# A change to a kernel

A Trainium2 kernel in raw Bass. Each change is traced through the code before it is run; then its result is given, and at the end why.

## The inputs

The reference program's inputs, by name, type and shape:

~~~text
x: float32 [16, 512, 128]
adj: float32 [512, 512]
L0_gnn_node_vec1: float32 [512, 10]
L0_gnn_node_vec2: float32 [10, 512]
L0_gnn_W: float32 [896, 128]
L0_gnn_b: float32 [128]
L1_gnn_W1: float32 [256, 128]
L1_gnn_b1: float32 [256]
L1_gnn_g1: float32 [256]
L1_gnn_be1: float32 [256]
L1_gnn_W2: float32 [128, 256]
L1_gnn_b2: float32 [128]
L1_gnn_g2: float32 [128]
L1_gnn_be2: float32 [128]
L2_gnn_Wg0: float32 [128, 128]
L2_gnn_bg0: float32 [128]
L2_gnn_Wg1: float32 [128, 128]
L2_gnn_bg1: float32 [128]
L2_gnn_Wih: float32 [4, 512, 128]
L2_gnn_Whh: float32 [4, 512, 128]
L2_gnn_bih: float32 [4, 512]
L2_gnn_bhh: float32 [4, 512]
L3_gnn_alpha_train: float32 [512]
L3_gnn_w: float32 [128, 128]
L3_gnn_d: float32 [128]
L3_gnn_fc_in_w: float32 [128, 128]
L3_gnn_fc_in_b: float32 [128]
~~~

## The kernel

This version passes the check below. Parts that the changes do not touch are left out, as marked.

~~~python
from contextlib import ExitStack
from math import comb
import concourse.bass as bass
from concourse import mybir
F32 = mybir.dt.float32
F32R = mybir.dt.float32r
ALU = mybir.AluOpType
ACT = mybir.ActivationFunctionType
AX_X = mybir.AxisListType.X
P = 128
B = 16
N = 512
D = 128
NT = N // P
HID = 256
HT = HID // P
# ... lines 17 to 21 left out
EPS = 1e-5
# ... lines 23 to 26 left out
def need(eng, sem, value):
    if isinstance(value, int) and value <= 0:
        return
    eng.wait_ge(sem, value)
class Chain:
    def __init__(self, eng, sem):
        self.eng, self.sem, self.base, self.n = eng, sem, 0, 0
    def link(self, ins):
        self.n += 1
        ins.then_inc(self.sem, 1)
        self.eng.wait_ge(self.sem, self.base + self.n)
def f32(ap):
    return ap.bitcast(F32)
def program(nc, x_t, adj_n, adj_t, nv1_t, nv2, l0_w, l0_b, w1_t, bn1, w2_t, bn2, wg, bg0, bg1,
# ... lines 41 to 44 left out
    with ExitStack() as whole:
        def sem(name):
            return whole.enter_context(nc.semaphore(name))
        def sb(name, shape, dt=F32):
            return whole.enter_context(nc.sbuf_tensor(name, shape, dt))
        exponent = whole.enter_context(nc.sbuf_tensor("exponent", [P, 8], F32))
        psum = whole.enter_context(nc.psum_tensor("psum", [P, 8, 512], F32))
        banks = [psum[:, i, :] for i in range(8)]
        ident = whole.enter_context(nc.sbuf_tensor("ident", [P, P], F32))
        scale2 = whole.enter_context(nc.sbuf_tensor("scale2", [P, 1], F32))
# ... lines 55 to 61 left out
        row_sums = sb("row_sums", [P, NT])
# ... lines 63 to 67 left out
        xt, x1 = sb("xt", [P, 2, N]), sb("x1", [P, 2, NT, D])
# ... lines 69 to 71 left out
        first_half(nc, sem, psum, banks, ident, exponent, scale2, shift2, x_t, adj_n, adj_t, nv1_t, nv2, l0_w, l0_b,
                   w1_t, bn1, w2_t, bn2, eye, wg, wih_t, whh_t, bih, bhh, adj_h, adj_l, wih_h, wih_l, whh_h, whh_l,
                   wg_h, wg_l, gate_bias, row_sums, x1_dram, o2_dram, raw, xt, x1, small, small_in, steps)
        second_half(nc, sem, psum, wg_parts, banks, ident, exponent, scale2, shift2, adj_h, adj_l, wih_h, wih_l, whh_h, whh_l,
                    wg_h, wg_l, gate_bias, row_sums, x1_dram, o2_dram, x2_dram, raw, xt, x1, small, steps, out)
class Roots:
    def __init__(self, asked, rooted, exponent):
        self.asked, self.rooted, self.exponent, self.base, self.n = asked, rooted, exponent, 0, 0
    def ask(self, dve, ins):
        self.n += 1
        ins.then_inc(self.asked, 1)
        dve.wait_ge(self.rooted, self.base + self.n)
    def answer(self, nc, pool, ap):
        self.n += 1
        pool.wait_ge(self.asked, self.base + self.n)
        nc.gpsimd.tensor_tensor(ap, ap, self.exponent[:, 0:ap.shape[-1]], ALU.pow).then_inc(self.rooted, 1)
def moments(nc, chain, stats, mv, tiles):
    even, odd = stats[:, 0:tiles, 0:3], stats[:, 0:tiles, 3:6]
    nc.vector.tensor_tensor(mv[:, 0, :], even[:, :, 1], odd[:, :, 1], ALU.add)
    nc.vector.tensor_tensor(mv[:, 1, :], even[:, :, 1], odd[:, :, 1], ALU.subtract)
    chain.link(nc.vector.tensor_tensor(mv[:, 2, :], even[:, :, 2], odd[:, :, 2], ALU.add))
    nc.vector.tensor_scalar(mv[:, 0, :], mv[:, 0, :], 0.5, None, ALU.mult)
    nc.vector.tensor_scalar(mv[:, 2, :], mv[:, 2, :], 1.0 / D, EPS, ALU.mult, ALU.add)
    chain.link(nc.vector.scalar_tensor_tensor(out=mv[:, 1, :], in0=mv[:, 1, :], scalar=0.25, in1=mv[:, 1, :],
                                              op0=ALU.mult, op1=ALU.mult))
class Norm:
    def __init__(self, sb, name, tiles):
        self.tiles = tiles
        self.stats, self.mv = sb(name + "_stats", [P, tiles, 6]), sb(name + "_mv", [P, 3, tiles])
        self.rstd, self.shift = sb(name + "_rstd", [P, tiles]), sb(name + "_shift", [P, tiles])
PAIRED = B // 2
# ... lines 103 to 107 left out
def first_half(nc, sem, psum, banks, ident, exponent, scale2, shift2, x_t, adj_n, adj_t, nv1_t, nv2, l0_w, l0_b,
               w1_t, bn1, w2_t, bn2, eye, wg, wih_t, whh_t, bih, bhh, adj_h, adj_l, wih_h, wih_l, whh_h, whh_l,
               wg_h, wg_l, gate_bias, row_sums, x1_dram, o2_dram, raw, xt, x1, small, small_in, steps):
    RANK = nv2.shape[0]
    with ExitStack() as ctx:
        def sb(name, shape, dt=F32):
            return ctx.enter_context(nc.sbuf_tensor(name, shape, dt))
        adjn = sb("adjn", [P, NT, N])
# ... lines 116 to 120 left out
        x1h, x1l = (shared[:, 1, 2 * i:2 * i + 2, :].rearrange("p i (t d) -> p i t d", d=D) for i in range(2))
        ahat_h, ahat_l = shared[:, 2, :, :], shared[:, 3, :, :]
        w1h, w1l = sb("w1h", [P, HID], F32R), sb("w1l", [P, HID], F32R)
        w2 = sb("w2", [P, HT, D])
        bias0 = sb("bias0", [1, D])
        bias_rows, wgs = (rows_bc[:, 2 * i * D:2 * (i + 1) * D].rearrange("p (k d) -> p k d", d=D) for i in range(2))
        bihs, bhhs = sb("bihs", [P, SKIPS, 4]), sb("bhhs", [P, SKIPS, 4])
        bn1s, bn2s = sb("bn1s", [P, 3, HT]), sb("bn2s", [P, 3])
        ones = sb("ones", [P, P])
        coef = sb("coef", [P, 4, NT])
        deg = sb("deg", [P, 4, NT])
        dinv = sb("dinv", [P, NT])
        smax = sb("smax", [P, 4, NT])
        mix = sb("mix", [P, 2, 2, NT, D])
        aggh, aggl = sb("aggh", [P, 2, N], F32R), sb("aggl", [P, 2, N], F32R)
        z = sb("z", [P, HT, B, N])
        nv1s, nv2s = z[0:RANK, 0, 0, :], z[0:RANK, 0, 1, :]
        diag, squares = (z[:, 1, i, :].rearrange("p (t d) -> p t d", d=P) for i in range(2))
# ... lines 139 to 145 left out
        zstats = sb("zstats", [P, HT, B, 6])
        stats, mv = sb("stats", [P, 2 * NT, 6]), sb("mv", [P, 3, 2 * NT])
        rstd, shift = sb("rstd", [P, 2 * NT]), sb("shift", [P, 2 * NT])
        zmv, sc1, sh1 = sb("zmv", [P, HT, 2]), sb("sc1", [P, HT]), sb("sh1", [P, HT])
        act1 = adjn[:].rearrange("p (q h) n -> p q h n", q=2)
        o2 = xt
        ostats, omv = sb("ostats", [P, B, 6]), sb("omv", [P, 2])
        spare = mix[:].rearrange("p q i t d -> p (q i t d)")
# ... lines 154 to 157 left out
        asked, rooted = sem("asked"), sem("rooted")
        exponent_ready, ones_ready = sem("exponent_ready"), sem("ones_ready")
        c_adjn, c_adjt, c_w, c_nv, c_rest, c_again = (sem(k) for k in ("c_adjn", "c_adjt", "c_w", "c_nv", "c_rest", "c_again"))
        c_small, c_an = sem("c_small"), sem("c_an")
        dve1, pe_setup = sem("dve1"), sem("pe_setup")
        logits_ready, max_ready, exp_ready = sem("logits_ready"), sem("max_ready"), sem("exp_ready")
        diag_ready, columns_summed = sem("diag_ready"), sem("columns_summed")
        wmix_ready, wmix_hi, dinv_spread, dinv_squared, ahat_scaled, ahat_ready, ahat_hi, ahat_lo = (
            sem(k) for k in ("wmix_ready", "wmix_hi", "dinv_spread", "dinv_squared", "ahat_scaled", "ahat_ready", "ahat_hi", "ahat_lo"))
        w1_hi, w1_lo, kept_hi, kept_lo = sem("w1_hi"), sem("w1_lo"), sem("kept_hi"), sem("kept_lo")
        weights_ready, bias_spread, bias_ready = sem("weights_ready"), sem("bias_spread"), sem("bias_ready")
        xt_loaded, xt_hi, xt_lo = [sem("xt_loaded0"), sem("xt_loaded1")], sem("xt_hi"), sem("xt_lo")
        prod_done, scaled, mixed, biased = sem("prod_done"), sem("scaled"), sem("mixed"), sem("biased")
        shift_ready = sem("shift_ready")
        x1_ready, x1_hi, x1_lo, x1_stored = sem("x1_ready"), sem("x1_hi"), sem("x1_lo"), [sem("x1_stored0"), sem("x1_stored1")]
# ... lines 173 to 179 stand in the diff
        nat_hi, nat_lo, at_hi, sums_spread = sem("nat_hi"), sem("nat_lo"), sem("at_hi"), sem("sums_spread")
        AGG = banks[6:8]
        def z_banks(q, i):
            return banks[6:8] if q < PAIRED - 2 else banks[2 * i:2 * i + 2]
        KEPT = ([(adj_h[:, t, :], adj_l[:, t, :], adjt[:, t, :]) for t in range(NT)]
                + [(wih_h[:, k, :], wih_l[:, k, :], adjn[:, k, :]) for k in range(SKIPS)]
                + [(whh_h[:, k, :], whh_l[:, k, :], logits[:, k, :]) for k in range(SKIPS - 1)]
                + [(wg_h[:], wg_l[:], wgs[:])])
        def kept_in(q):
            return range(2 * (q - 2), 2 * (q - 1)) if 2 <= q < PAIRED else range(0)
# ... lines 190 to 195 left out
        def tile(ap, i):
            return ap[:, i * P:(i + 1) * P]
        def stores_before(b, par):
            return 8 * (b - par)
        def phase_a(slot):
            for q in range(PAIRED + 2):
                slot(q, q < PAIRED, q + 1 < PAIRED, 1 <= q <= PAIRED, q >= 2)
        @block.sync
        def _(sp):
# ... lines 205 to 208 left out
            sp.dma_start(adjn[:], adj_n).then_inc(c_adjn, 16)
            for dst, src in ((w1raw, w1_t), (w2[:], w2_t), (bn1s[:], bn1), (bn2s[:], bn2), (wgs[:], wg), (bihs[:], bih), (bhhs[:], bhh)):
                sp.dma_start(dst, src).then_inc(c_rest, 16)
            def slot(q, now, more, one, two):
# ... lines 213 to 220 left out
                if one and now:
                    for i in range(2):
                        sp.wait_ge(x1_ready, 2 * q - 1 + i)
                        sp.dma_start(x1_dram[2 * q - 2 + i], x1[:, i, :, :].rearrange("p t d -> p (t d)")).then_inc(x1_stored[i], 16)
                if q == 1:
                    sp.wait_ge(columns_summed, 1)
                    for dst, src in ((adjn[:], wih_t), (logits[:, 0:SKIPS - 1, :], whh_t)):
                        sp.dma_start(dst, src).then_inc(c_again, 16)
            phase_a(slot)
            def spill(b, par):
                sp.wait_ge(o2_kept, b + 1)
                sp.dma_start(o2_dram[b], o2[:, par, :]).then_inc(o2_stored[par], 16)
            sp.wait_ge(kept_lo, len(KEPT))
            sp.dma_start(logits, adj_n).then_inc(c_an, 16)
            for b in range(B - 2):
                spill(b, b % 2)
            for par in range(2):
                sp.wait_ge(x1_stored[par], 16 * (B // 2 - 1))
                sp.wait_ge(o2_stored[par], 16 * (B // 2 - 1))
# ... lines 240 to 242 left out
        def _(pool):
            roots = Roots(asked, rooted, exponent)
            nc.gpsimd.memset(exponent[:], -0.5).then_inc(exponent_ready, 1)
            pool.wait_ge(exponent_ready, 1)
            def split_x(q, i):
                pool.wait_ge(xt_hi, 2 * q + i + 1)
                nc.gpsimd.tensor_tensor(xtl[:, i, :], xt[:, i, :], f32(xth[:, i, :]), ALU.subtract).then_inc(xt_lo, 1)
            def add_bias(q, t):
                pool.wait_ge(mixed, NT * q + t + 1)
                m = mix[:, q % 2, :, t, :]
                nc.gpsimd.tensor_tensor(m, m, bias_rows[:], ALU.add).then_inc(biased, 1)
            def split_x1(q, i):
                pool.wait_ge(x1_hi, 2 * q + i + 1)
                nc.gpsimd.tensor_tensor(x1l[:, i, :, :], x1[:, i, :, :], f32(x1h[:, i, :, :]), ALU.subtract).then_inc(x1_lo, 1)
            def square_dinv():
                pool.wait_ge(dinv_spread, 1)
                nc.gpsimd.tensor_tensor(squares, diag, diag, ALU.mult).then_inc(dinv_squared, 1)
            def low_ahat(t):
                pool.wait_ge(ahat_hi, t + 1)
                nc.gpsimd.tensor_tensor(ahat_l[:, t, :], ahat[:, t, :], f32(ahat_h[:, t, :]), ALU.subtract).then_inc(ahat_lo, 1)
            def low_w1():
                pool.wait_ge(w1_hi, 1)
                nc.gpsimd.tensor_tensor(w1l[:], w1raw, f32(w1h[:]), ALU.subtract).then_inc(w1_lo, 1)
            def slot(q, now, more, one, two):
                if q == 1:
                    low_ahat(0)
                    low_ahat(1)
                for t in range(2):
                    if now:
# ... lines 272 to 278 stand in the diff
                if now:
# ... lines 280 to 291 stand in the diff
                    roots.answer(nc, pool, rstd[:])
                if q == PAIRED:
                    nc.gpsimd.tensor_tensor(gate_bias[:], bihs[:], bhhs[:], ALU.add)
            for i in range(2):
                split_x(0, i)
            pool.wait_ge(c_adjt, 16)
            for t in range(NT):
                ins = nc.gpsimd.tensor_tensor(diag[:, t, :], tile(adjt[:, t, :], t), ident[:], ALU.mult)
            ins.then_inc(diag_ready, 1)
            pool.wait_ge(bias_ready, 1)
            phase_a(slot)
            def spread_diagonal(v, column):
                for t in range(NT):
                    ins = nc.gpsimd.tensor_scalar(diags[v][:, t, :], ident[:], column[:, t:t + 1], None, ALU.mult)
                ins.then_inc(cols_ready, 1)
            def less_identity():
                pool.wait_ge(c_an, 16)
                pool.wait_ge(kept_lo, len(KEPT))
                for t in range(NT):
                    nc.gpsimd.tensor_tensor(tile(at[:, t, :], t), tile(at[:, t, :], t), ident[:], ALU.subtract)
                    ins = nc.gpsimd.tensor_tensor(tile(an[:, t, :], t), tile(an[:, t, :], t), ident[:], ALU.subtract)
# ... lines 313 to 317 left out
            def low_t(t):
                pool.wait_ge(at_hi, t + 1)
                nc.gpsimd.tensor_tensor(at_l[:, t, :], at[:, t, :], f32(at_h[:, t, :]), ALU.subtract)
# ... lines 321 to 323 left out
            pool.wait_ge(x1_ready, B)
            spread_diagonal(0, row_sums)
            roots.answer(nc, pool, sc1[:])
# ... lines 327 to 346 left out
            roots.answer(nc, pool, scale2[:])
        @block.scalar
        def _(act):
            act.dma_start(ident[:], eye).then_inc(c_w, 16)
            act.dma_start(wraw[:], l0_w).then_inc(c_w, 16)
            act.dma_start(bias0[:], l0_b).then_inc(c_w, 16)
            act.dma_start(adjt, adj_t).then_inc(c_adjt, 16)
            def split_x(q, i):
                act.wait_ge(xt_loaded[i], 16 * (q + 1))
                need(act, prod_done, NT * q)
                nc.scalar.copy(xth[:, i, :], xt[:, i, :]).then_inc(xt_hi, 1)
            def relu_logits(t):
                act.wait_ge(pe_setup, t + 1)
                nc.scalar.activation(logits[:, t, :], banks[4 + t][:], ACT.Relu).then_inc(logits_ready, 1)
            def exp_logits(t):
                act.wait_ge(max_ready, t + 1)
                nc.scalar.activation(logits[:, t, :], logits[:, t, :], ACT.Exp, bias=smax[:, 1, t:t + 1],
                                     accum_out=smax[:, 2, t:t + 1]).then_inc(exp_ready, 1)
            def sum_columns(tiles):
# ... lines 366 to 368 left out
                for t in tiles:
                    ins = nc.scalar.activation(logits[:, t, :], adjt[:, t, :], ACT.Identity, accum_out=deg[:, 0, t:t + 1])
# ... lines 371 to 374 left out
            nc.scalar.copy(wmix_h[:], wmix).then_inc(wmix_hi, 1)
            for i in range(2):
                split_x(0, i)
            relu_logits(1)
            relu_logits(2)
            exp_logits(0)
# ... lines 381 to 395 stand in the diff
                    need(act, x1_stored[i], 16 * q)
                    need(act, x1_lo, 2 * q - 1 + i)
                for t in tiles:
                    k = NT * i + t
                    ins = nc.scalar.activation(x1[:, i, t, :], mix[:, q % 2, i, t, :], ACT.Identity,
                                               scale=rstd[:, k:k + 1], bias=shift[:, k:k + 1])
# ... lines 402 to 408 stand in the diff
                act.wait_ge(agg_done, 2 * q + i + 1)
                need(act, z_done, HT * (2 * q - 1 + i))
                nc.scalar.copy(aggh[:, i, :], AGG[i][:]).then_inc(agg_hi, 1)
            def keep_z(q, i):
                b = 2 * q + i
                for h in range(HT):
                    act.wait_ge(z_done, HT * b + h + 1)
                    nc.scalar.copy(z[:, h, b, :], z_banks(q, i)[h][:]).then_inc(z_kept, 1)
            def split_ahat():
                act.wait_ge(ahat_ready, 1)
                for t in range(NT):
                    nc.scalar.copy(ahat_h[:, t, :], ahat[:, t, :]).then_inc(ahat_hi, 1)
            def split_kept(n):
                if n == NT:
                    act.wait_ge(c_again, 32)
                high, low, whole = KEPT[n]
                nc.scalar.copy(high, whole).then_inc(kept_hi, 1)
            def slot(q, now, more, one, two):
                if now:
# ... lines 428 to 430 left out
                if one and q > 1:
                    norm(q - 1, 0, range(NT))
                if now:
                    scale_first(q, 1)
                if q == 0:
                    sum_columns((2, 3))
                if q == 1:
                    norm(0, 0, range(NT))
# ... lines 439 to 450 stand in the diff
                    keep_z(q - 2, 1)
                if one and now:
# ... lines 453 to 458 stand in the diff
                if q == 1:
                    act.wait_ge(c_rest, 16 * 7)
                    nc.scalar.copy(w1h[:], w1raw).then_inc(w1_hi, 1)
                for n in kept_in(q):
                    split_kept(n)
                if one:
# ... lines 465 to 471 left out
            def relu(b, par):
                need(act, o2_done, b - 1)
                for h in range(HT):
                    nc.scalar.activation(act1[:, par, h, :], z[:, h, b, :], ACT.Relu,
                                         bias=sh1[:, h:h + 1], scale=sc1[:, h:h + 1]).then_inc(r_ready, 1)
            def keep_spread(v):
                act.wait_ge(k_bc, v + 1)
                if v == 0:
                    nc.scalar.copy(rows_bc[:], banks[2][:]).then_inc(rates_spread, 1)
                else:
                    nc.scalar.copy(rates_bc, banks[3][:]).then_inc(rates_spread, 1)
            def high_n(t):
                act.wait_ge(an_ready, 1)
                act.wait_ge(rates_ready, 1)
                nc.scalar.activation(nat_h[:, t, :], an[:, t, :], ACT.Identity, scale=rates[:, t:t + 1]).then_inc(nat_hi, 1)
            def high_t(t):
                act.wait_ge(at_ready, t + 1)
                nc.scalar.copy(at_h[:, t, :], at[:, t, :]).then_inc(at_hi, 1)
            for b in range(B):
# ... lines 491 to 498 left out
        def _(dve):
            chain = Chain(dve, dve1)
            roots = Roots(asked, rooted, exponent)
            nc.vector.memset(ones[:], 1.0).then_inc(ones_ready, 1)
            dve.wait_ge(c_w, 48)
            nc.vector.tensor_tensor(wmix[:, 0, :], wraw[:, 0, :], ident[:], ALU.add)
            nc.vector.tensor_tensor(wmix[:, 1:3, :], wraw[:, 1:3, :], wraw[:, 3:5, :], ALU.add)
            nc.vector.tensor_copy(wmix[:, 3:5, :], wraw[:, 5:7, :]).then_inc(wmix_ready, 1)
            def logits_max(t):
                dve.wait_ge(logits_ready, t + 1)
                chain.link(nc.vector.reduce_max(smax[:, 0, t:t + 1], logits[:, t, :], AX_X))
                nc.vector.tensor_scalar(smax[:, 1, t:t + 1], smax[:, 0, t:t + 1], -1.0, None, ALU.mult).then_inc(max_ready, 1)
            logits_max(0)
            dve.wait_ge(wmix_hi, 1)
# ... lines 513 to 522 stand in the diff
            chain.link(nc.vector.reciprocal(smax[:, 3, :], smax[:, 2, :]))
            chain.link(nc.vector.tensor_tensor(coef[:, 2, :], smax[:, 2, :], smax[:, 3, :], ALU.mult))
            chain.link(nc.vector.tensor_tensor(coef[:, 3, :], coef[:, 2, :], coef[:, 2, :], ALU.mult))
            def ask_dinv():
                dve.wait_ge(diag_ready, 1)
                nc.vector.reduce_sum(deg[:, 1, :], diag, AX_X)
                dve.wait_ge(columns_summed, 1)
# ... lines 530 to 540 stand in the diff
                for t in range(NT):
                    ins = nc.vector.scalar_tensor_tensor(out=ahat[:, t, :], in0=adjt[:, t, :], scalar=dinv[:, t:t + 1],
                                                         in1=banks[7][:], op0=ALU.mult, op1=ALU.mult)
                ins.then_inc(ahat_scaled, 1)
            def ahat_diagonal():
                dve.wait_ge(ahat_scaled, 1)
                dve.wait_ge(dinv_squared, 1)
                nc.vector.tensor_tensor(on_diagonal, on_diagonal, squares, ALU.add).then_inc(ahat_ready, 1)
            def combine(q, t):
                m = mix[:, q % 2, :, t, :]
                dve.wait_ge(scaled, NT * q + t + 1)
                for k in (2, 3, 4):
                    chain.link(nc.vector.scalar_tensor_tensor(out=m, in0=scaled_block(t, k), scalar=coef[:, k - 1, t:t + 1],
                                                              in1=m, op0=ALU.mult, op1=ALU.add))
                nc.vector.tensor_tensor(m, m, scaled_block(t, 0), ALU.add).then_inc(mixed, 1)
# ... lines 556 to 563 stand in the diff
                    dve.wait_ge(biased, NT * q + t + 1)
                    for i in range(2):
                        ins = nc.vector.bn_stats(stats[:, NT * i + t, :], mix[:, q % 2, i, t, :])
                return ins
            def low_agg(q, i):
                dve.wait_ge(agg_hi, 2 * q + i + 1)
                nc.vector.tensor_tensor(aggl[:, i, :], AGG[i][:], f32(aggh[:, i, :]), ALU.subtract).then_inc(agg_lo, 1)
            def shift_of(q):
# ... lines 572 to 577 stand in the diff
                nc.vector.tensor_tensor(low, whole, f32(high), ALU.subtract).then_inc(kept_lo, 1)
            def slot(q, now, more, one, two):
                if now:
                    combine(q, 0)
# ... lines 582 to 593 stand in the diff
                    count_mix(q, (2,))
                if one:
                    low_agg(q - 1, 0)
                if now:
                    need(dve, x1_ready, 2 * q)
                    chain.link(count_mix(q, (NT - 1,)))
                    moments(nc, chain, stats, mv, 2 * NT)
                    nc.vector.tensor_tensor(rstd[:], mv[:, 1, :], mv[:, 2, :], ALU.add).then_inc(asked, 1)
                if q == 0:
                    scale_ahat()
                if two:
# ... lines 605 to 613 stand in the diff
            phase_a(slot)
            roots.base, roots.n = PAIRED + 1, 0
            dve.wait_ge(z_counted, B)
            for h in range(HT):
                ins = nc.vector.bn_aggr(zmv[:, h, :], zstats[:, h, :, :].rearrange("p b s -> p (b s)"))
            chain.link(ins)
            nc.vector.tensor_tensor(sh1[:], zmv[:, :, 0], bn1s[:, 0, :], ALU.add)
            roots.ask(dve, nc.vector.tensor_scalar(sc1[:], zmv[:, :, 1], EPS, None, ALU.add))
            nc.vector.tensor_tensor(sh1[:], bn1s[:, 0, :], sh1[:], ALU.subtract)
            chain.link(nc.vector.tensor_tensor(sc1[:], sc1[:], bn1s[:, 1, :], ALU.mult))
            chain.link(nc.vector.tensor_tensor(sh1[:], sh1[:], sc1[:], ALU.mult))
            nc.vector.tensor_tensor(sh1[:], sh1[:], bn1s[:, 2, :], ALU.add).then_inc(bn1_ready, 1)
# ... lines 626 to 632 stand in the diff
                nc.vector.scalar_tensor_tensor(out=nat_l[:, t, :], in0=an[:, t, :], scalar=rates[:, t:t + 1], in1=f32(nat_h[:, t, :]),
                                               op0=ALU.mult, op1=ALU.subtract).then_inc(nat_lo, 1)
            for b in range(B):
                keep_o2(b, b % 2)
                if 5 <= b < 9:
                    low_n(b - 5)
# ... lines 639 to 645 stand in the diff
            chain.link(nc.vector.tensor_tensor(shift2[:], shift2[:], bn2s[:, 2:3], ALU.add))
        @block.tensor
        def _(pe):
            def keep_busy(times, bank):
                operand = wmix_h[:].rearrange("p k d -> p (k d)")
                for _ in range(times):
                    pe.matmul(banks[bank][:], wmix_h[:, 0, :], operand[:, 0:N], start=True, stop=True)
            pe.wait_ge(ones_ready, 1)
            for _ in range(4):
                pe.matmul(tile(banks[0][:], 0), ones[:], ones[:], start=True, stop=True)
# ... lines 656 to 663 stand in the diff
                    pe.wait_ge(xt_lo, 2 * q + 2)
                need(pe, mixed, NT * q + t - 1)
                first = 3 * (t % 2)
                wh, wl = wmix_h[:].rearrange("p k d -> p (k d)"), wmix_l[:].rearrange("p k d -> p (k d)")
                for i in range(2):
                    x = (tile(xth[:, i, :], t), tile(xtl[:, i, :], t))
# ... lines 670 to 672 left out
            def hidden(q, i):
                if q >= PAIRED - 2:
                    pe.wait_ge(agg_lo, 2 * q + i + 1)
                    pe.wait_ge(mixed, NT * PAIRED)
                    pe.wait_ge(z_kept, HT * (2 * (q - 1) + i + 1))
                elif i == 0:
                    pe.wait_ge(agg_lo, 2 * q + 2)
                else:
                    pe.wait_ge(z_kept, HT * (2 * q + 1))
                for h in range(HT):
                    matmul3(pe, z_banks(q, i)[h][:], (tile(w1h[:], h), tile(w1l[:], h)), (aggh[:, i, :], aggl[:, i, :]),
                            True, True).then_inc(z_done, 1)
            def aggregate(q, i):
                pe.wait_ge(x1_lo, 2 * q + i + 1)
                if q < PAIRED - 1:
                    need(pe, z_kept, HT * 2 * q)
                else:
                    pe.wait_ge(agg_lo, 2 * q - 1 + i)
                for t in range(NT):
                    if q == 0 and i == 0:
                        pe.wait_ge(ahat_lo, t + 1)
                    mm = matmul3(pe, AGG[i][:], (x1h[:, i, t, :], x1l[:, i, t, :]), (ahat_h[:, t, :], ahat_l[:, t, :]),
                                 t == 0, t == NT - 1)
                mm.then_inc(agg_done, 1)
            def slot(q, now, more, one, two):
                if now:
# ... lines 699 to 706 stand in the diff
                    pe.wait_ge(w1_lo, 1)
                if two:
                    hidden(q - 2, 0)
                if now:
                    products(q, 2)
# ... lines 712 to 718 stand in the diff
                    keep_busy(12, 7)
                    pe.wait_ge(dinv_spread, 1)
# ... lines 721 to 727 stand in the diff
                if one:
                    for i in range(2):
                        aggregate(q - 1, i)
            phase_a(slot)
            keep_busy(12, 4)
            def second(b, par):
                need(pe, o2_counted, b - 1)
                for h in range(HT):
                    pe.wait_ge(r_ready, HT * b + h + 1)
                    mm = pe.matmul(banks[par][:], w2[:, h, :], act1[:, par, h, :], start=(h == 0), stop=(h == HT - 1))
                mm.then_inc(o2_done, 1)
            def spread_column(v):
                pe.wait_ge(cols_ready, v + 1)
                for t in range(NT):
# ... lines 742 to 747 stand in the diff
                if b == 1:
                    spread_column(1)
            keep_busy(16, 4)
BABY = 3
POWERS = [1, 2, 3]
KS = STEPS + 1
ROWS = 2 * BABY
def second_half(nc, sem, psum, wg_parts, banks, ident, exponent, scale2, shift2, adj_h, adj_l, wih_h, wih_l, whh_h, whh_l,
                wg_h, wg_l, gate_bias, row_sums, x1_dram, o2_dram, x2_dram, raw, o2_pair, x1_pair, small, steps, out):
    with ExitStack() as ctx:
        def sb(name, shape, dt=F32):
            return ctx.enter_context(nc.sbuf_tensor(name, shape, dt))
# ... lines 760 to 766 left out
        o2 = [o2_pair[:, (B - 1 - j) % 2, :] for j in range(GB)]
        x2 = [x1_pair[:, (B - 1 - j) % 2, :, :] for j in range(GB)]
# ... lines 769 to 780 left out
        with ExitStack() as early:
            def scratch(name, shape, dt=F32):
                return early.enter_context(nc.sbuf_tensor(name, shape, dt))
# ... lines 784 to 814 left out
        def wide_tile(n, t):
            return banks[wide_first(n) + t // 2][:, (t % 2) * 2 * D:(t % 2 + 1) * 2 * D]
# ... lines 817 to 821 left out
        def product_banks(g, j):
            if isinstance(g, int) and g == G - 1:
                return banks[0:2] if j == 1 else banks[2:4]
# ... lines 825 to 839 left out
        lws_ready, bcols_zero, vpad_zero, weff_done, k_chain = (
            sem(k) for k in ("lws_ready", "bcols_zero", "vpad_zero", "weff_done", "k_chain"))
        p_done, p_hi, p_lo = sem("p_done"), sem("p_hi"), sem("p_lo")
        b_done, b_kept, v_kept, f_done, f_kept = (sem(k) for k in ("b_done", "b_kept", "v_kept", "f_done", "f_kept"))
        e_ready, e_hi, bc_done, bc_kept, vt_done, vt_kept, q_done, bias_kept, constants_ready = (
            sem(k) for k in ("e_ready", "e_hi", "bc_done", "bc_kept", "vt_done", "vt_kept", "q_done", "bias_kept", "constants_ready"))
        s = {name: sem(name) for name in (
# ... lines 847 to 852 left out
        front_loaded, x2_stored = ([sem(f"{k}{j}") for j in range(GB)] for k in ("front_loaded", "x2_stored"))
# ... lines 854 to 862 left out
        power_done, power_hi, power_lo = ([sem(f"{k}{j}") for j in range(GB)] for k in ("power_done", "power_hi", "power_lo"))
# ... lines 864 to 866 left out
        out_stored = [sem(f"out_stored{j}") for j in range(GB)]
        GATE_BANK = {0: 0, 2: 1, 1: 2, 3: 3}
        FB = banks[4:6]
        UB = banks[6:8]
        HB = [banks[GATE_BANK[1]], FB[0]]
# ... lines 872 to 874 left out
        def tile(ap, i):
            return ap[:, i * P:(i + 1) * P]
# ... lines 877 to 1031 left out
        def _(sp):
            def backwards(n):
                return n * -1 + (B - 1)
            def prep(g, j):
# ... lines 1036 to 1038 left out
                sp.dma_start(o2[j], o2_dram[b]).then_inc(front_loaded[j], 16)
# ... lines 1040 to 1072 left out
        def _(pool):
            chain = Chain(pool, s["pool_links"])
            def root(norm, asked, shifted, count, tiles=None):
                pool.wait_ge(asked, count)
# ... lines 1077 to 1079 left out
                rstd = norm.rstd[:, tiles]
# ... lines 1081 to 1089 left out
                nc.gpsimd.tensor_tensor(norm.shift[:, tiles], mean, rstd, ALU.mult).then_inc(shifted, 1)
            def power_of(norm, asked, shifted, count, tiles=None):
                pool.wait_ge(asked, count)
                tiles = tiles or slice(0, norm.tiles)
                rstd = norm.rstd[:, tiles]
                chain.link(nc.gpsimd.tensor_tensor(rstd, rstd, exponent[:, 0:rstd.shape[-1]], ALU.pow))
                nc.gpsimd.tensor_tensor(norm.shift[:, tiles], norm.mv[:, 0, tiles], rstd, ALU.mult).then_inc(shifted, 1)
            def turn(g, j):
                (power_of if g == 0 else root)(x2_norm[j], x2_asked, x2_shift, GB * g + j + 1)
            def norm(g, j):
# ... lines 1100 to 1102 left out
                nc.gpsimd.tensor_tensor(low[:], x2[j], f32(high[:]), ALU.subtract).then_inc(x2_lo, 1)
            def x3sum(g, j):
                (power_of if g == G - 1 else root)(x3_norm[j], x3_asked, x3_shift, GB * g + j + 1)
            def x3split(g, j):
# ... lines 1107 to 1109 left out
                nc.gpsimd.tensor_tensor(low[:], x3[:, j, :, :], f32(high[:]), ALU.subtract).then_inc(x3_lo, 1)
# ... lines 1111 to 1125 left out
            def split_e():
                pool.wait_ge(e_hi, 1)
                nc.gpsimd.tensor_tensor(e_l[:], e[:], f32(e_h[:]), ALU.subtract).then_inc(constants_ready, 1)
# ... lines 1129 to 1131 left out
        def _(act):
# ... lines 1133 to 1146 left out
            def evens(g, low):
                act.wait_ge(state_ready, CELLS * g + GB)
                ones, twos = (in1_l, in2_l) if low else (in1_h, in2_h)
# ... lines 1150 to 1155 left out
            def rest(g, low):
                act.wait_ge(state_ready, CELLS * g + GB + 2)
                ones, twos = (in1_l, in2_l) if low else (in1_h, in2_h)
# ... lines 1159 to 1170 left out
            def prep(g, j):
# ... lines 1172 to 1174 left out
                nc.scalar.activation(o2[j], o2[j], ACT.Identity, scale=scale2[:, 0:1], bias=shift2[:, 0:1]).then_inc(normed2, 1)
            def norm(g, j):
# ... lines 1177 to 1182 left out
                nc.scalar.copy(nodes(n)[0][:], x2[j]).then_inc(x2_hi, 1)
            def gather(g, j, conv):
                n = GB * g + j
                act.wait_ge(gathered, conv_of(n, conv))
                nc.scalar.copy(gathers(n)[0], FB[j][:]).then_inc(gat_hi, 1)
# ... lines 1188 to 1193 left out
            def x3split(g, j):
# ... lines 1195 to 1198 left out
                nc.scalar.copy(x3_parts(g, j)[0][:], x3[:, j, :, :]).then_inc(x3_hi, 1)
            def x3t(g, j):
# ... lines 1201 to 1203 left out
                nc.scalar.copy(powers(g, j)[0][0], product_banks(g, j)[j][:]).then_inc(power_hi[j], 1)
            def power(g, j, k):
                act.wait_ge(power_done[j], BABY * g + k + 1)
                nc.scalar.copy(powers(g, j)[0][k], product_banks(g, j)[(j + k) % 2][:]).then_inc(power_hi[j], 1)
            def coefs(g, j, half):
                need(act, inner_done, 2 * g)
                for t in (2 * half, 2 * half + 1):
                    bank = product_banks(g, j)[t % 2]
                    act.wait_ge(coef_done, NT * (GB * g + j) + t + 1)
                    nc.scalar.copy(gh[:, t, j, :], bank[:, 2 * D:3 * D]).then_inc(coef_hi, 1)
            def inner(g, half):
                need(act, giant_done, 2 * g)
                act.wait_ge(inner_summed, 2 * g + half + 1)
                nc.scalar.copy(halves(vh, half), halves(z1, half)).then_inc(inner_hi, 1)
# ... lines 1218 to 1237 left out
            def high(k, t):
                act.wait_ge(p_done, NT * k + t + 1)
                nc.scalar.copy(pow_h[k + 1][:, t, :], product_bank(k, t)[:]).then_inc(p_hi, 1)
            def split_e():
                act.wait_ge(e_ready, 1)
                nc.scalar.copy(e_h[:], e[:]).then_inc(e_hi, 1)
# ... lines 1244 to 1253 left out
        def _(dve):
            chain = Chain(dve, links)
            def cell_step(g, c):
# ... lines 1257 to 1270 left out
                if t < p - 1:
                    nc.vector.tensor_tensor(st_h[:, 0:n], o[:, 0:n], tc[:, 0:n], ALU.mult).then_inc(state_hi, 1)
                    chain.link(nc.vector.tensor_tensor(whole_h[:, 0:n], o[:, 0:n], tc[:, 0:n], ALU.mult))
                    nc.vector.tensor_tensor(st_l[:, 0:n], whole_h[:, 0:n], f32(st_h[:, 0:n]), ALU.subtract).then_inc(state_ready, 1)
# ... lines 1275 to 1277 left out
                for (a, _), (b, dst_h) in zip(outputs(c, o, in1_h, in2_h), outputs(c, tc, in1_h, in2_h)):
                    ins = nc.vector.tensor_tensor(dst_h, a, b, ALU.mult)
                ins.then_inc(state_hi, 1)
                chain.link(nc.vector.tensor_tensor(whole_h[:, 0:n], o[:, 0:n], tc[:, 0:n], ALU.mult))
                for (a, dst_l), (_, dst_h) in zip(outputs(c, whole_h, in1_l, in2_l), outputs(c, whole_h, in1_h, in2_h)):
                    ins = nc.vector.tensor_tensor(dst_l, a, f32(dst_h), ALU.subtract)
                ins.then_inc(state_ready, 1)
            def stats_of(norm, tiles, asked, first=0):
                for i, ap in enumerate(tiles, first):
                    ins = nc.vector.bn_stats(norm.stats[:, i, :], ap)
                ins.then_inc(asked, 1)
            def spread_of(norm, tiles, asked, first=0):
# ... lines 1290 to 1301 left out
                nc.vector.tensor_tensor(norm.rstd[:, columns], gap, var, ALU.add).then_inc(asked, 1)
# ... lines 1303 to 1309 left out
            def gather(g, j, conv):
# ... lines 1311 to 1313 left out
                nc.vector.tensor_tensor(low, FB[j][:], f32(high), ALU.subtract).then_inc(gat_lo, 1)
            def weight0(g, j):
# ... lines 1316 to 1323 left out
                nc.vector.scalar_tensor_tensor(out=flat(low[:]), in0=pre[:, j, :], scalar=0.0, in1=f32(flat(high[:])),
                                               op0=ALU.max, op1=ALU.subtract).then_inc(h1_lo, 1)
# ... lines 1326 to 1335 left out
            def x3t(g, j):
                dve.wait_ge(power_hi[j], BABY * g + 1)
                high, low = powers(g, j)
                nc.vector.tensor_tensor(low[0], product_banks(g, j)[j][:], f32(high[0]), ALU.subtract).then_inc(power_lo[j], 1)
            def power(g, j, k):
                dve.wait_ge(power_hi[j], BABY * g + k + 1)
                high, low = powers(g, j)
                nc.vector.tensor_tensor(low[k], product_banks(g, j)[(j + k) % 2][:], f32(high[k]), ALU.subtract).then_inc(power_lo[j], 1)
            def coefs(g, j, half):
# ... lines 1345 to 1348 left out
                for t in (2 * half, 2 * half + 1):
# ... lines 1350 to 1353 left out
                    nc.vector.tensor_tensor(gl[:, t, j, :], bank[:, 2 * D:3 * D], f32(gh[:, t, j, :]),
                                            ALU.subtract).then_inc(coef_lo, 1)
# ... lines 1356 to 1359 left out
            def inner_low(g, half):
                dve.wait_ge(inner_hi, 2 * g + half + 1)
                nc.vector.tensor_tensor(halves(vl, half), halves(z1, half), f32(halves(vh, half)),
                                        ALU.subtract).then_inc(inner_lo, 1)
# ... lines 1364 to 1366 left out
            def x3low(g, j):
# ... lines 1368 to 1370 left out
                nc.vector.tensor_tensor(low[:], x3[:, j, :, :], f32(high[:]), ALU.subtract).then_inc(x3_lo, 1)
# ... lines 1372 to 1383 left out
            def layer_input(g, j):
                dve.wait_ge(h_hi, GB * g + j + 1)
                nc.vector.scalar_tensor_tensor(out=whole_rows(in1_l)[:, j, :], in0=pre[:, j, :], scalar=0.0, in1=f32(whole_rows(in1_h)[:, j, :]),
                                               op0=ALU.max, op1=ALU.subtract).then_inc(h_ready, 1)
# ... lines 1388 to 1397 left out
            def low(k, t):
                dve.wait_ge(p_hi, NT * k + t + 1)
                nc.vector.tensor_tensor(pow_l[k + 1][:, t, :], product_bank(k, t)[:], f32(pow_h[k + 1][:, t, :]),
                                        ALU.subtract).then_inc(p_lo, 1)
# ... lines 1402 to 1409 left out
            def row_sum():
# ... lines 1411 to 1419 left out
                nc.vector.tensor_tensor(vpad_l[:], vpad[:], f32(vpad_h[:]), ALU.subtract).then_inc(v_kept, 1)
# ... lines 1421 to 1444 left out
            def mix(j):
# ... lines 1446 to 1448 left out
                for k in range(STEPS - j):
                    ek = e[:, k % BABY, k // BABY, :]
                    factor = DT * comb(j + k, k) + (1.0 if j == 0 and k == 0 else 0.0)
                    ins = nc.vector.scalar_tensor_tensor(out=ek, in0=bp[:, j, :], scalar=factor, in1=ek,
# ... lines 1453 to 1476 left out
        def _(pe):
# ... lines 1478 to 1629 left out
            def weff():
                pe.wait_ge(lws_ready, 1)
                pe.matmul(tile(banks[0][:], 0), lws[:], lw[:], start=True, stop=True).then_inc(weff_done, 1)
# ... lines 1633 to 1740 left out
~~~

## The check

Each version is built for the chip and then run in the instruction-level simulator with its race detector on. The run must end, and the outputs must be finite and agree with the reference within bounds. A version can fail by a data race, a semaphore race, a deadlock, NaN or inf, wrong values, a read of memory that it has not written, or a refusal by the build. The simulator fills memory that was never written with NaN and refuses most reads of bytes that still belong to an earlier tile.

## Change 1, to the kernel above

~~~diff
--- before.py
+++ after.py
@@ -173,7 +173,7 @@
         agg_done, agg_hi, agg_lo = sem("agg_done"), sem("agg_hi"), sem("agg_lo")
         z_done, z_kept, z_counted = sem("z_done"), sem("z_kept"), sem("z_counted")
         bn1_ready = sem("bn1_ready")
-        r_ready = sem("r_ready")
+        r_ready, row_summed = sem("r_ready"), sem("row_summed")
         o2_done, o2_kept, o2_counted, o2_stored = sem("o2_done"), sem("o2_kept"), sem("o2_counted"), [sem("o2_stored0"), sem("o2_stored1")]
         k_alpha, rates_ready, cols_ready, k_bc, rates_spread, an_ready, at_ready = (
             sem(k) for k in ("k_alpha", "rates_ready", "cols_ready", "k_bc", "rates_spread", "an_ready", "at_ready"))
@@ -272,7 +272,7 @@
                         add_bias(q, t)
                     if q == 1:
                         low_ahat(2 + t)
-                    if one:
+                    if one and q < PAIRED:
                         split_x1(q - 1, t)
                 if q == 0:
                     roots.answer(nc, pool, dinv[:])
@@ -280,12 +280,12 @@
                     add_bias(q, 2)
                 if more:
                     split_x(q + 1, 0)
-                if q == 0:
-                    square_dinv()
                 if now:
                     add_bias(q, 3)
                 if more:
                     split_x(q + 1, 1)
+                if q == 0:
+                    square_dinv()
                 if q == 1:
                     low_w1()
                 if now:
@@ -381,15 +381,22 @@
             exp_logits(1)
             relu_logits(3)
             exp_logits(2)
+            act.wait_ge(c_adjn, 16)
+            nc.scalar.activation(adjn[:, NT - 1, :], adjn[:, NT - 1, :], ACT.Identity, accum_out=coef[:, 0, NT - 1:NT]).then_inc(row_summed, 1)
             exp_logits(3)
             act.wait_ge(bias_spread, 1)
             for i in range(2):
-                ins = nc.scalar.copy(bias_rows[:, i, :], tile(banks[6][:], 0))
+                ins = nc.scalar.copy(bias_rows[:, i, :], tile(banks[3][:], 0))
             ins.then_inc(bias_ready, 1)
             def scale_first(q, t):
                 act.wait_ge(prod_done, NT * q + t + 1)
                 nc.scalar.activation(mix[:, q % 2, :, t, :], scaled_block(t, 1), ACT.Identity,
                                      scale=coef[:, 0, t:t + 1]).then_inc(scaled, 1)
+            def spread_dinv():
+                act.wait_ge(rooted, 1)
+                for t in range(NT):
+                    ins = nc.scalar.activation(diag[:, t, :], ident[:], ACT.Identity, scale=dinv[:, t:t + 1])
+                ins.then_inc(dinv_spread, 1)
             def norm(q, i, tiles):
                 if 0 in tiles:
                     act.wait_ge(shift_ready, q + 1)
@@ -402,7 +409,7 @@
                 if NT - 1 in tiles:
                     ins.then_inc(x1_ready, 1)
             def split_x1(q, i):
-                act.wait_ge(x1_ready, 2 * q + i + 1)
+                act.wait_ge(x1_ready, B if q == PAIRED - 1 else 2 * q + i + 1)
                 need(act, agg_done, 2 * q - 1 + i)
                 nc.scalar.copy(x1h[:, i, :, :], x1[:, i, :, :]).then_inc(x1_hi, 1)
             def split_agg(q, i):
@@ -439,12 +446,12 @@
                     split_ahat()
                 if one:
                     split_x1(q - 1, 0)
+                if q == PAIRED:
+                    split_x1(q - 1, 1)
                 if two:
                     keep_z(q - 2, 0)
-                if one:
+                if one and now:
                     norm(q - 1, 1, range(NT))
-                if q == PAIRED:
-                    split_x1(q - 1, 1)
                 if now:
                     scale_first(q, 2)
                 if two:
@@ -453,6 +460,8 @@
                     split_x1(q - 1, 1)
                 if now:
                     scale_first(q, 3)
+                if q == 0:
+                    spread_dinv()
                 if more:
                     for i in range(2):
                         split_x(q + 1, i)
@@ -513,10 +522,10 @@
             nc.vector.tensor_tensor(wmix_l[:], wmix, f32(wmix_h[:]), ALU.subtract).then_inc(weights_ready, 1)
             logits_max(1)
             logits_max(2)
+            logits_max(3)
             dve.wait_ge(c_adjn, 16)
-            nc.vector.reduce_sum(coef[:, 0, 0:2], adjn[:, 0:2, :], AX_X)
-            logits_max(3)
-            chain.link(nc.vector.reduce_sum(coef[:, 0, 2:4], adjn[:, 2:4, :], AX_X))
+            chain.link(nc.vector.reduce_sum(coef[:, 0, 0:NT - 1], adjn[:, 0:NT - 1, :], AX_X))
+            dve.wait_ge(row_summed, 1)
             nc.vector.tensor_copy(row_sums[:], coef[:, 0, :])
             nc.vector.tensor_tensor(coef[:, 1, :], coef[:, 0, :], coef[:, 0, :], ALU.mult)
             dve.wait_ge(exp_ready, NT)
@@ -530,11 +539,6 @@
                 chain.link(nc.vector.tensor_tensor(deg[:, 2, :], coef[:, 0, :], deg[:, 0, :], ALU.add))
                 chain.link(nc.vector.tensor_tensor(deg[:, 3, :], deg[:, 2, :], deg[:, 1, :], ALU.subtract))
                 nc.vector.tensor_scalar(dinv[:], deg[:, 3, :], 1.0, None, ALU.add).then_inc(asked, 1)
-            def spread_dinv():
-                dve.wait_ge(rooted, 1)
-                for t in range(NT):
-                    ins = nc.vector.tensor_scalar(diag[:, t, :], ident[:], dinv[:, t:t + 1], None, ALU.mult)
-                ins.then_inc(dinv_spread, 1)
             def scale_ahat():
                 dve.wait_ge(dinv_spread, 1)
                 dve.wait_ge(pe_setup, NT + 1)
@@ -556,8 +560,12 @@
             def count_z(q, i):
                 b = 2 * q + i
                 for h in range(HT):
-                    dve.wait_ge(z_kept, HT * b + h + 1)
-                    ins = nc.vector.bn_stats(zstats[:, h, b, :], z[:, h, b, :])
+                    if q == PAIRED - 1:
+                        dve.wait_ge(z_done, HT * b + h + 1)
+                        ins = nc.vector.bn_stats(zstats[:, h, b, :], z_banks(q, i)[h][:])
+                    else:
+                        dve.wait_ge(z_kept, HT * b + h + 1)
+                        ins = nc.vector.bn_stats(zstats[:, h, b, :], z[:, h, b, :])
                 ins.then_inc(z_counted, 1)
             def count_mix(q, tiles):
                 for t in tiles:
@@ -572,6 +580,19 @@
                 dve.wait_ge(rooted, q + 2)
                 nc.vector.scalar_tensor_tensor(out=shift[:], in0=mv[:, 0, :], scalar=-1.0, in1=rstd[:],
                                                op0=ALU.mult, op1=ALU.mult).then_inc(shift_ready, 1)
+            def norm_last():
+                q, i = PAIRED - 1, 1
+                dve.wait_ge(shift_ready, q + 1)
+                dve.wait_ge(x1_stored[i], 16 * q)
+                dve.wait_ge(x1_lo, 2 * q)
+                for t in range(NT):
+                    k = NT * i + t
+                    ins = nc.vector.tensor_scalar(x1[:, i, t, :], mix[:, q % 2, i, t, :], rstd[:, k:k + 1], shift[:, k:k + 1],
+                                                  ALU.mult, ALU.add)
+                ins.then_inc(x1_ready, 1)
+            def low_last(i):
+                dve.wait_ge(x1_hi, B - 1 + i)
+                nc.vector.tensor_tensor(x1l[:, i, :, :], x1[:, i, :, :], f32(x1h[:, i, :, :]), ALU.subtract).then_inc(x1_lo, 1)
             def low_kept(n):
                 high, low, whole = KEPT[n]
                 dve.wait_ge(kept_hi, n + 1)
@@ -582,12 +603,14 @@
                     combine(q, 1)
                 if q == 0:
                     ask_dinv()
+                if q == PAIRED:
+                    norm_last()
+                    for i in range(2):
+                        low_last(i)
                 if two:
                     count_z(q - 2, 0)
                 if now:
                     combine(q, 2)
-                if q == 0:
-                    spread_dinv()
                 if now:
                     count_mix(q, (0, 1))
                     combine(q, 3)
@@ -605,9 +628,11 @@
                     count_z(q - 2, 1)
                 if one:
                     low_agg(q - 1, 1)
+                if q == PAIRED - 1:
+                    shift_of(q)
                 for n in kept_in(q):
                     low_kept(n)
-                if now:
+                if now and q < PAIRED - 1:
                     shift_of(q)
                 if q == 0:
                     ahat_diagonal()
@@ -626,7 +651,8 @@
             def keep_o2(b, par):
                 dve.wait_ge(o2_done, b + 1)
                 need(dve, o2_stored[par], stores_before(b, par))
-                nc.vector.tensor_copy(o2[:, par, :], banks[par][:]).then_inc(o2_kept, 1)
+                if b < B - 1:
+                    nc.vector.tensor_copy(o2[:, par, :], banks[par][:]).then_inc(o2_kept, 1)
                 nc.vector.bn_stats(ostats[:, b, :], banks[par][:]).then_inc(o2_counted, 1)
             def low_n(t):
                 dve.wait_ge(nat_hi, t + 1)
@@ -639,7 +665,9 @@
             dve.wait_ge(o2_counted, B)
             chain.link(nc.vector.bn_aggr(omv[:], ostats[:].rearrange("p b s -> p (b s)")))
             nc.vector.tensor_tensor(shift2[:], omv[:, 0:1], bn2s[:, 0:1], ALU.add)
-            roots.ask(dve, nc.vector.tensor_scalar(scale2[:], omv[:, 1:2], EPS, None, ALU.add))
+            nc.vector.tensor_scalar(scale2[:], omv[:, 1:2], EPS, None, ALU.add).then_inc(asked, 1)
+            nc.vector.tensor_copy(o2[:, (B - 1) % 2, :], banks[(B - 1) % 2][:]).then_inc(o2_kept, 1)
+            dve.wait_ge(rooted, PAIRED + 3)
             nc.vector.tensor_tensor(shift2[:], bn2s[:, 0:1], shift2[:], ALU.subtract)
             chain.link(nc.vector.tensor_tensor(scale2[:], scale2[:], bn2s[:, 1:2], ALU.mult))
             chain.link(nc.vector.tensor_tensor(shift2[:], shift2[:], scale2[:], ALU.mult))
@@ -656,8 +684,9 @@
             pe.wait_ge(c_nv, 32)
             for t in range(NT):
                 pe.matmul(banks[4 + t][:], tile(nv1s, t), nv2s, start=True, stop=True).then_inc(pe_setup, 1)
+            pe.wait_ge(c_w, 48)
+            pe.matmul(tile(banks[3][:], 0), ones[0:1, :], bias0[:], start=True, stop=True).then_inc(bias_spread, 1)
             pe.wait_ge(weights_ready, 1)
-            keep_busy(4, 0)
             def products(q, t):
                 if t == 0:
                     pe.wait_ge(xt_hi, 2 * q + 2)
@@ -699,8 +728,7 @@
                     products(q, 0)
                 if q == 0:
                     pe.wait_ge(logits_ready, NT)
-                    pe.wait_ge(ones_ready, 1)
-                    pe.matmul(tile(banks[6][:], 0), ones[0:1, :], bias0[:], start=True, stop=True).then_inc(bias_spread, 1)
+                    pe.wait_ge(bias_ready, 1)
                 if now:
                     products(q, 1)
                 if q == 2:
@@ -712,7 +740,7 @@
                 if two:
                     hidden(q - 2, 1)
                 if q == PAIRED:
-                    keep_busy(9, 4)
+                    keep_busy(4, 4)
                 if now:
                     products(q, 3)
                 if q == 0:
@@ -721,7 +749,6 @@
                     for t in range(NT):
                         mm = pe.matmul(tile(banks[7][:], t), ones[:], diag[:, t, :], start=True, stop=True)
                     mm.then_inc(pe_setup, 1)
-                    pe.wait_ge(bias_ready, 1)
                     keep_busy(8, 6)
                 if q == 1:
                     keep_busy(12, 6)
@@ -742,6 +769,7 @@
                     mm = pe.matmul(tile(banks[2 + v][:], t), ones[:], diags[v][:, t, :], start=True, stop=True)
                 mm.then_inc(k_bc, 1)
             pe.wait_ge(z_kept, HT * B)
+            pe.wait_ge(z_counted, B)
             spread_column(0)
             for b in range(B):
                 second(b, b % 2)
~~~

### Trace

1. Inventory, in diff order.
- New semaphore `row_summed`.
- Pool `split_x1` only for q < 8. `square_dinv` moves after `add_bias(0,3)` and `split_x(1,1)`.
- ACT adds an in-place Identity over `adjn[:, 3, :]` with accumulator output `coef[:, 0, 3]`. The bias copy now reads banks[3] instead of banks[6].
- `spread_dinv` (writes `diag`, increments `dinv_spread`) moves from DVE to ACT, after `scale_first(0,3)`.
- ACT `split_x1(7, i)` waits `x1_ready` 16. `norm(7,1)` leaves ACT.
- DVE now runs `logits_max(3)` first, then one reduce over `adjn[:, 0:3, :]` into `coef[:, 0, 0:3]`, then waits `row_summed`.
- `count_z(7, i)` reads `z_banks(7, i)` in PSUM after `z_done`.
- New DVE `norm_last` and `low_last` write `x1[:, 1]` and `x1l`. `shift_of(7)` moves before `low_kept`.
- The last `o2` copy moves after the statistics. The root is asked without an immediate wait, then `rooted` 11 is awaited.
- PE: the bias matmul goes to banks[3] in setup, `keep_busy` counts change, and `z_counted` B is awaited before `spread_column(0)`.

2. Bias in banks[3]. PE waits `ones_ready`, `c_nv` 32 and `c_w` 48, then writes columns 0..127 of banks[3] with `start=True`. ACT copies after `bias_spread`, and `bias_ready` follows. `products(0,0)` has `first = 0`; `products(0,1)` has `first = 3` and is now behind `pe.wait_ge(bias_ready, 1)`. Could that wait be circular? `bias_ready` needs `exp_logits(3)`, so `max_ready` 4, so `logits_ready` 4, so `pe_setup` 4, which comes earlier on PE. No cycle, and the bank is free when the product writes it.

3. In-place row sum. ACT waits `c_adjn`, then touches tile 3 only, while DVE reads tiles 0..2. The later DMA over `adjn` at q = 1 waits `x1_ready` 1 and `columns_summed`. `x1_ready` follows `shift_ready`, hence DVE beyond its `row_summed` wait. Both the ACT access and the DVE reads are covered. `coef[:, 0, 3]` is read by DVE after `row_summed`.

4. Who reads the other columns of `coef`? `scale_first(0, t)` on ACT reads `scale=coef[:, 0, t:t + 1]` after only `act.wait_ge(prod_done, NT * q + t + 1)`. Is the DVE reduce ordered before it?
- Before the change: `coef[:, 0, 0:2]` was reduced, then `logits_max(3)` incremented `max_ready` to 4, and ACT awaited 4 in `exp_logits(3)`. A later DVE instruction's completion was therefore seen by ACT before t = 0 and t = 1.
- After the change: `max_ready` reaches 4 before the reduce is issued. ACT's `exp_logits(3)` no longer says anything about it.

5. Other routes to that order for t = 0.
- `prod_done` 1 comes from `products(0,0)`, which follows `weights_ready` (incremented before `logits_max(1)`), `xt_hi` 2 and `xt_lo` 2 (from ACT and Pool). `need(pe, mixed, NT * q + t - 1)` is need(-1), no wait.
- `bias_spread` depends on DMAs and `ones`.
- `row_summed` goes from ACT to DVE, the wrong direction.

For t = 1, `need(mixed, 0)` is also empty, and `bias_ready` comes from ACT. For t = 2, `mixed` 1 is awaited, which comes after DVE's chain link, so t = 2 and 3 are safe. Nothing printed orders `scale_first(0,0)` or `(0,1)` after the write of `coef[:, 0, 0:3]`. Lines 366 to 368 and 428 to 430 are left out; a wait there cannot be judged. On the printed lines this is an unordered write and read of the same SBUF bytes across DVE and ACT.

6. `spread_dinv` on ACT. It waits `rooted` 1, which needs `asked` 1 from `ask_dinv`, which needs `diag_ready` and `columns_summed`; `sum_columns((2,3))` is earlier on ACT. DVE's `reduce_sum` over `diag` precedes `asked`, so overwriting `diag` is ordered. PE waits `dinv_spread` before reading. Pool's `square_dinv` now sits after `split_x(1,1)`, which needs `xt_hi` 4, which ACT gives after `spread_dinv` and `prod_done` 4. PE reaches `prod_done` 4 without `dinv_squared`. No cycle.

7. The last pair, slot q = 8. `shift_ready` is 8. DVE waits `x1_stored[1]` 112: stores of b = 1, 3, .., 13 are seven, 7 × 16 = 112. `x1_lo` 14 is also Pool's final count. ACT `norm(7,0)` waits `x1_lo` 14 and increments `x1_ready`; DVE adds the other. Can the two increments satisfy a wait ambiguously? The only waits above 14 are for 16, so both are required. Then `x1_hi` 15, 16, and `low_last` waits 15, 16; PE aggregates at `x1_lo` 15, 16. `x1l[:, 1]` reuse is covered, since ACT awaited `agg_done` 14 before `x1_hi` 16. This part closes.

8. `count_z(7, i)`, slot q = 9. `z_banks(7,0)` is banks[0:2], and `z_banks(7,1)` is banks[2:4]. On ACT, `keep_z(7, i)` waits `z_done` HT*b + h + 1 and copies `z_banks(q, i)[h]`. On DVE, `dve.wait_ge(z_done, HT * b + h + 1)` is followed by `bn_stats` of the same bank. For b = 14, h = 0 both await 29 and read banks[0]. Does anything separate the two reads? DVE no longer waits `z_kept` here, and ACT has no wait on `z_counted`.

The Trainium skill's PSUM page states that two different engines on one bank and quadrant at once raise `PSUM_COLLISION`, with a ScalarE read against a VectorE read included, and that colliding readers mostly return wrong data. This is a second unordered pair, on PSUM. Whether the simulator's detector counts read against read is not shown.

9. Reuse of those banks by PE. `keep_busy(12, 4)` uses banks[4]. `second` and `spread_column` come after `z_kept` 32 and `z_counted` 16; `z_counted` increments once per (q, i), 16 in all. Overwrites are ordered.

10. The o2 tail. For b = 15 the copy is deferred. `o2_counted` 16 is given by the statistics, and no later `second` writes banks[1]. `rooted` is 1 + 8 + 1 + 1 = 11 = PAIRED + 3. `need(dve, o2_stored[1], ...)` for b = 15 was already awaited in `keep_o2`. `spill` runs for b < 14 only, so no store awaits the deferred copy. Closes.

11. Weighing. The counts and the handover of the last pair hold. The earliest fault is the read of `coef[:, 0, 0:1]` by ACT with no order against DVE's reduce, because `logits_max(3)` moved in front of it. It is met in slot 0. Later, ACT and DVE read banks[0..3] together with no order. Both are races on memory. The missing order is what the detector meets. The forecast is a data race; the remaining doubt lies in the left-out ACT lines.

Verdict before the run: it fails with a data race (chance of passing: 22 in 100).

### Result

The version failed with a data race.

~~~text
RaceCondition: Single-core race (core 0)
READ(coef) without proper synchronization with prior op WRITE(coef) which is DVE instruction #14, but this READ is only synchronized with DVE instructions through #13.
Prior Instruction I-928 : DVE TensorReduce wait:S[c_adjn]>=16 out=[dt.float32@coef_set:[[16, 128], [1, 3]]] in=[dt.float32@adjn_set:[[2048, 128], [512, 3], [1, 512]]] op=AluOpType.add axis=AxisListType.X  update:S[dve1]++1
Current Instruction I-435 : ACT Activation wait:S[prod_done]>=1 out=[dt.float32@mix_set:[[2048, 128], [512, 2], [1, 128]]] in=[dt.float32@psum_set+1152:[[4096, 128], [256, 2], [1, 128]], 0, dt.float32@coef_set:[[16, 128], [1, 1]], 0] func=ActivationFunctionType.Identity  update:S[scaled]++1
~~~

## Trying a fix

Steps 4 and 5 found it: DVE instruction #14 is the `coef` reduce; `max_ready` 4 covers DVE only through #13; I-435 is `scale_first(0, 0)`. ACT needs the fifth `dve1` link. Step 8's unordered PSUM reads need ACT to wait for `z_counted`.

~~~diff
--- before.py
+++ after.py
@@ -389,4 +389,5 @@
                 ins = nc.scalar.copy(bias_rows[:, i, :], tile(banks[3][:], 0))
             ins.then_inc(bias_ready, 1)
+            act.wait_ge(dve1, NT + 1)
             def scale_first(q, t):
                 act.wait_ge(prod_done, NT * q + t + 1)
@@ -419,4 +420,6 @@
             def keep_z(q, i):
                 b = 2 * q + i
+                if q == PAIRED - 1:
+                    act.wait_ge(z_counted, b + 1)
                 for h in range(HT):
                     act.wait_ge(z_done, HT * b + h + 1)
~~~

Four `logits_max` links and the reduce make `dve1` 5, before `scale_first`. Later links follow the counted ones, so the count is stable, and the reduce needs nothing later from ACT. The last `keep_z` copies now follow DVE's counts; those need `z_done` 30 and 32, and `hidden(7, i)` waits only for `z_kept` 26 and 28, so no cycle appears. A hidden fault in the last pair or left-out lines is the remaining risk. Chance of passing: 83 in 100.

The patched version passed the check.

The run confirms that the patched version is free of the reported race under the check; the patched version was not run on a chip. The `dve1` wait cures the fault. The `z_counted` wait orders the last pair's copies after DVE's counts and gives up their overlap; no run tested it alone. "waits only for `z_kept` 26 and 28" is false: `hidden(7, i)` also awaits `agg_lo` and `mixed`. DVE gives both before it counts the last pair, so the conclusion stands.

## Why change 1 failed

The deciding rule comes from the message: a read must be synchronized with the prior write. Before the change the first reduce stood ahead of `logits_max(3)`, so ACT's wait in `exp_logits(3)` covered columns 0 and 1, and `mixed` covered 2 and 3. The Trainium skill's architecture overview calls unsynchronized access by independent engines a real hazard, so a chip could scale `mix` by a stale `coef` (not run).

The trace in hindsight. The forecast of a data race was right, and steps 4 and 5 decided it. The first result settles the doubt about the left-out ACT lines for t = 0; t = 1 was not reached there, and in the patched version it follows the same `dve1` wait in ACT's program order.

Step 7 is false in "ACT `norm(7,0)` waits `x1_lo` 14": `need(act, x1_lo, 2 * q - 1 + i)` gives 13. Its conclusion stands.

Step 8's shared bank reads were not reached in the first run, and the patched version does not have them, since ACT awaits `z_counted` 15 and 16 before the copies. Whether the checker objects to such reads stays open.

To carry over. When a producer is moved past an instruction whose increment another engine awaits, list every reader that relied on that later increment for its order, and see that some other wait still orders each of them after the producer.
